# Pruning of cross-engine waits judged redundant in the pipelined transformer layer, with the output store's completion wait moved onto the sync queue

A Trainium2 kernel in raw Bass, reviewed for correctness before it was run.

## The reference

~~~python
import numpy as np
import jax
import jax.numpy as jnp
def _softmax(x, axis=-1):
    return jax.nn.softmax(x, axis=axis)
def _gelu(x):
    return jax.nn.gelu(x, approximate=True)
def _silu(x):
    return jax.nn.silu(x)
def _sigmoid(x):
    return jax.nn.sigmoid(x)
def _layernorm(x, axis=-1, eps=1e-05):
    m = jnp.mean(x, axis=axis, keepdims=True)
    v = jnp.var(x, axis=axis, keepdims=True)
    return (x - m) / jnp.sqrt(v + eps)
def _scatter_add(tgt, idx, src, axis=0):
    return tgt.at[idx].add(src)
def _segment_sum(src, seg, n):
    return jax.ops.segment_sum(src, seg, n)
kernel_name = 'mk_seq_preln_d1_jaxref_r8_1d0f19'
def setup_inputs(seed: int=0):
    np.random.seed(seed)
    _w = jnp.asarray
    def _L0_attn_setup():
        import jax, jax.numpy as jnp
        import numpy as np
        B, T, D, H = (2, 256, 128, 16)
        DH = D // H
        ROPE_BASE = 10000.0
        def _rope(Xh, cos, sin):
            x0 = Xh[..., 0::2]
            x1 = Xh[..., 1::2]
            r0 = cos * x0 - sin * x1
            r1 = sin * x0 + cos * x1
            return jnp.stack((r0, r1), axis=-1).reshape(Xh.shape)
        key = jax.random.key(seed)
        ks = jax.random.split(key, 5)
        s = 1.0 / np.sqrt(D)
        return {'X': jax.random.normal(ks[0], (B, T, D), dtype=jnp.float32), 'W_q': jax.random.normal(ks[1], (D, D), dtype=jnp.float32) * s, 'W_k': jax.random.normal(ks[2], (D, D), dtype=jnp.float32) * s, 'W_v': jax.random.normal(ks[3], (D, D), dtype=jnp.float32) * s, 'W_o': jax.random.normal(ks[4], (D, D), dtype=jnp.float32) * s}
    _L0_attn_in = _L0_attn_setup()
    def _L0_ffn_setup():
        import jax, jax.numpy as jnp
        import numpy as np
        DIM = 128
        HIDDEN = 384
        SCALE = 1.0 / 127.0
        def _dequant(w_int, dtype):
            return w_int.astype(dtype) * jnp.asarray(SCALE, dtype)
        key = jax.random.key(seed)
        k_x, k_g, k_u, k_d = jax.random.split(key, 4)
        x = jax.random.normal(k_x, (4, 256, DIM), dtype=jnp.float32)
        w_gate = jax.random.randint(k_g, (HIDDEN, DIM), -127, 128, dtype=jnp.int32)
        w_up = jax.random.randint(k_u, (HIDDEN, DIM), -127, 128, dtype=jnp.int32)
        w_down = jax.random.randint(k_d, (DIM, HIDDEN), -127, 128, dtype=jnp.int32)
        return {'x': x, 'w_gate': w_gate, 'w_up': w_up, 'w_down': w_down}
    _L0_ffn_in = _L0_ffn_setup()
    _d = {'L0_attn_X': _L0_attn_in['X'], 'L0_attn_W_q': _L0_attn_in['W_q'], 'L0_attn_W_k': _L0_attn_in['W_k'], 'L0_attn_W_v': _L0_attn_in['W_v'], 'L0_attn_W_o': _L0_attn_in['W_o'], 'L0_ffn_w_gate': _L0_ffn_in['w_gate'], 'L0_ffn_w_up': _L0_ffn_in['w_up'], 'L0_ffn_w_down': _L0_ffn_in['w_down']}
    _x0 = _d['L0_attn_X']
    _d['L0_attn_X'] = jax.random.normal(jax.random.fold_in(jax.random.key(seed), 1), (4, 512, 128), dtype=_x0.dtype)
    del _x0
    return _d
def reference(L0_attn_X, L0_attn_W_q, L0_attn_W_k, L0_attn_W_v, L0_attn_W_o, L0_ffn_w_gate, L0_ffn_w_up, L0_ffn_w_down):
    def _L0_attn_ref(X, W_q, W_k, W_v, W_o):
        import jax, jax.numpy as jnp
        import numpy as np
        B, T, D, H = (2, 256, 128, 16)
        DH = D // H
        ROPE_BASE = 10000.0
        def _rope(Xh, cos, sin):
            x0 = Xh[..., 0::2]
            x1 = Xh[..., 1::2]
            r0 = cos * x0 - sin * x1
            r1 = sin * x0 + cos * x1
            return jnp.stack((r0, r1), axis=-1).reshape(Xh.shape)
        b, t, d = X.shape
        Q = X @ W_q.T
        K = X @ W_k.T
        V = X @ W_v.T
        Qh = Q.reshape(b, t, H, DH).transpose(0, 2, 1, 3)
        Kh = K.reshape(b, t, H, DH).transpose(0, 2, 1, 3)
        Vh = V.reshape(b, t, H, DH).transpose(0, 2, 1, 3)
        theta = ROPE_BASE ** (-2.0 * jnp.arange(DH // 2, dtype=jnp.float32) / DH)
        pos = jnp.arange(t, dtype=jnp.float32)
        angles = pos[:, None] * theta[None, :]
        cos = jnp.cos(angles).astype(Qh.dtype)
        sin = jnp.sin(angles).astype(Qh.dtype)
        Qr = _rope(Qh, cos, sin)
        Kr = _rope(Kh, cos, sin)
        scores = jnp.einsum('bhqd,bhkd->bhqk', Qr, Kr) * DH ** (-0.5)
        causal = jnp.triu(jnp.ones((t, t), dtype=bool), 1)
        neg = jnp.finfo(scores.dtype).min
        scores = jnp.where(causal[None, None], neg, scores)
        pattern = jax.nn.softmax(scores, axis=-1)
        heads = jnp.einsum('bhqk,bhkd->bhqd', pattern, Vh)
        out = heads.transpose(0, 2, 1, 3).reshape(b, t, d)
        return out @ W_o.T
    def _L0_ffn_ref(x, w_gate, w_up, w_down):
        import jax, jax.numpy as jnp
        import numpy as np
        DIM = 128
        HIDDEN = 384
        SCALE = 1.0 / 127.0
        def _dequant(w_int, dtype):
            return w_int.astype(dtype) * jnp.asarray(SCALE, dtype)
        wg = _dequant(w_gate, x.dtype)
        wu = _dequant(w_up, x.dtype)
        wd = _dequant(w_down, x.dtype)
        gate = jnp.einsum('bsd,hd->bsh', x, wg)
        up = jnp.einsum('bsd,hd->bsh', x, wu)
        h = jax.nn.silu(gate) * up
        return jnp.einsum('bsh,dh->bsd', h, wd)
    x = L0_attn_X
    x = x + _L0_attn_ref(_layernorm(x, axis=-1), L0_attn_W_q, L0_attn_W_k, L0_attn_W_v, L0_attn_W_o)
    x = x + _L0_ffn_ref(_layernorm(x, axis=-1), L0_ffn_w_gate, L0_ffn_w_up, L0_ffn_w_down)
    return x
_drawn_inputs = setup_inputs
def setup_inputs(seed=0):
    import zlib
    import numpy as np
    out = dict(_drawn_inputs(seed))
    spreads = {}
    factors = {}
    for name, (base, spread) in spreads.items():
        noise = np.random.default_rng([zlib.crc32(name.encode()), seed]).standard_normal(out[name].shape)
        drawn = base * np.exp(spread * noise) if base else spread * noise
        out[name] = jnp.asarray(drawn.astype(out[name].dtype))
    for name, factor in factors.items():
        out[name] = (out[name] * factor).astype(out[name].dtype)
    return out
~~~

## The kernel before

This version passed the check below.

~~~python
from contextlib import ExitStack
import concourse.bass as bass
from concourse import mybir
B, T, D = 4, 512, 128
H, DH = 16, 8
P = 128
NB = T // P
HID = 384
NC = HID // P
UH = 4
G = H // UH
EPS = 1e-5
SCALE = float(DH) ** -0.5
W_SCALE = 1.0 / 127.0
MASKED = -1e30
Q_PART = [0, 0, 0, 1, 1, 2]
K_PART = [0, 1, 2, 0, 1, 0]
TERMS = len(Q_PART)
XR = TERMS * DH
MR = 3
NAT = [(3, a, 1) for a in range(4)] + [(2, a, 1) for a in range(4)] + [(1, 0, 2), (1, 2, 2), (0, 0, 4)]
STS = ([[(a, 0, 0)] for a in range(4)] + [[(a, 1, 0), (a, 3, 384)] for a in range(4)]
       + [[(2 * p, 2, 0), (2 * p + 1, 2, 256)] for p in range(2)])
PLACE = {(a, kb): (n, c) for n, pieces in enumerate(STS) for a, kb, c in pieces}
NN, NS = len(NAT), len(STS)
POS = 14
ST_AT = 4
PV_AT = {3: 0, 5: 1, 7: 3, 9: 2}
def layer_kernel(nc, X_d, WqT, WqsT, WkT, WksT, WvT, WoT, WgT, WuT, WdT, cos_d, sin_d, ident_d, mask_d, out_d):
    F32, BF16, I32 = mybir.dt.float32, mybir.dt.bfloat16, mybir.dt.int32
    ALU, ACT, AX = mybir.AluOpType, mybir.ActivationFunctionType, mybir.AxisListType
    x_v = X_d.rearrange("b (i p) d -> b p i d", p=P)
    out_v = out_d.rearrange("b (i p) d -> b p i d", p=P)
    q_scr = nc.dram_tensor("q_scr", [B, XR + MR, H, T], BF16, kind="Internal").ap()
    k_scr = nc.dram_tensor("k_scr", [B, XR, H, T], BF16, kind="Internal").ap()
    ctx = ExitStack()
    with ctx:
        def sb(name, shape, dt=F32):
            return ctx.enter_context(nc.sbuf_tensor(name, shape, dt))
        def sem(name):
            return ctx.enter_context(nc.semaphore(name))
        def bank(name):
            return ctx.enter_context(nc.psum_tensor(name, [P, T], F32))
        x_sb = sb("x_sb", [P, B * NB, D])
        w_proj = sb("w_proj", [P, 6, D])
        w_int = sb("w_int", [P, 3, HID], I32)
        w_ffn = sb("w_ffn", [P, 3, HID])
        cos, sin = sb("cos", [P, T]), sb("sin", [P, T])
        ident, ident16 = sb("ident", [P, P]), sb("ident16", [P, P], BF16)
        mask, mask16 = sb("mask", [P, P]), sb("mask16", [P, P], BF16)
        minus = sb("minus", [P, T], BF16)
        qx, kx = sb("qx", [P, H, T], BF16), sb("kx", [P, H, T], BF16)
        stats, mean_var, rstd = sb("stats", [P, NB, 6]), sb("mean_var", [P, NB, 2]), sb("rstd", [P, NB])
        stats2, mean_var2, rstd2 = sb("stats2", [P, NB, 6]), sb("mean_var2", [P, NB, 2]), sb("rstd2", [P, NB])
        power = sb("power", [P, NB])
        xn, xnT = sb("xn", [P, NB, D]), sb("xnT", [P, T])
        rot = sb("rot", [P, 4, T])
        rest = sb("rest", [P, 2, T])
        parts = sb("parts", [P, 2, 3, T], BF16)
        v_nat = sb("v_nat", [P, NB, D])
        v_aug = sb("v_aug", [P, NB, H, 32])
        m_row = sb("m_row", [P, UH * NB])
        m_rest = sb("m_rest", [P, UH * NB])
        m_parts = sb("m_parts", [P, 3, UH * NB], BF16)
        mT = sb("mT", [3 * UH * NB, P], BF16)
        pT = sb("pT", [P, 2, NS, T])
        o_sb = sb("o_sb", [P, 2, T])
        denom = sb("denom", [P, NB, 8])
        o_nat, oT = sb("o_nat", [P, NB, D]), sb("oT", [P, T])
        x2, xn2, xn2T = sb("x2", [P, NB, D]), sb("xn2", [P, NB, D]), sb("xn2T", [P, T])
        th, gated = sb("th", [P, T]), sb("gated", [P, T])
        hT = sb("hT", [P, NC, T])
        nat_b = [bank("nat0"), bank("nat1")]
        st_b = [bank("st0"), bank("st1")]
        o_b = [bank("o0"), bank("o1")]
        m_b = [bank("misc0"), bank("misc1")]
        x0_in, x_in, w_in, wi_in = sem("x0_in"), sem("x_in"), sem("w_in"), sem("wi_in")
        c_in, zero_w = sem("c_in"), sem("zero_w")
        ones_in, scr_q, scr_k = sem("ones_in"), sem("scr_q"), sem("scr_k")
        pair_in = [sem("pair0_in"), sem("pair1_in")]
        m_in = [sem("m_in0"), sem("m_in1")]
        stored = sem("stored")
        nat_done, st_done, pv_done, mt_done = sem("nat_done"), sem("st_done"), sem("pv_done"), sem("mt_done")
        xt_done, proj_done, ot_done, ont_done = sem("xt_done"), sem("proj_done"), sem("ot_done"), sem("ont_done")
        wo_done, x2t_done, gu_done, down_done = sem("wo_done"), sem("x2t_done"), sem("gu_done"), sem("down_done")
        max_done, rot_done, const_done = sem("max_done"), sem("rot_done"), sem("const_done")
        ln1, ln2, xn_done, xn2_done = sem("ln1"), sem("ln2"), sem("xn_done"), sem("xn2_done")
        denom_done, onat_done, x2_done = sem("denom_done"), sem("onat_done"), sem("x2_done")
        gated_done, h_done, y_done = sem("gated_done"), sem("h_done"), sem("y_done")
        exp_done, mtc_done, xtc_done, vc_done = sem("exp_done"), sem("mtc_done"), sem("xtc_done"), sem("vc_done")
        oc_done, ontc_done, x2tc_done, tanh_done = sem("oc_done"), sem("ontc_done"), sem("x2tc_done"), sem("tanh_done")
        clear_done, mp, mask_done = sem("clear_done"), sem("mp"), sem("mask_done")
        split, va_done, rs1_done, rs2_done = sem("split"), sem("va_done"), sem("rs1_done"), sem("rs2_done")
        MASKS = 5
        MP, SPLIT = 4, 5
        block = ctx.enter_context(nc.Block())
        @block.tensor
        def _(pe):
            def nat_step(u, g, i):
                j, a0, n = NAT[i]
                w = P * (j + 1)
                out = nat_b[(i + g * NN) % 2]
                pe.wait_ge(max_done, u * NN + i - 1) if not (isinstance(u, int) and u * NN + i < 2) else None
                o3 = out[:, 0:n * w].rearrange("p (a k) -> p a k", a=n)
                pe.matmul(o3[:, :, P * j:w], ident16[:, :],
                          mask16[:, :].unsqueeze(1).broadcast_to([P, n, P]) if n > 1 else mask16[:, :].unsqueeze(1),
                          start=True, stop=False, skip_group_check=True)
                for a in range(n):
                    h = UH * g + a0 + a
                    mm = pe.matmul(o3[:, a, :], qx[:, h, P * j:P * j + P], kx[:, h, 0:w],
                                   start=False, stop=True, skip_group_check=True)
                mm.then_inc(nat_done, 1)
            def st_step(u, b, g, i):
                if i == 0:
                    pe.wait_ge(m_in[g % 2], 16 * (G // 2 * b + g // 2 + 1))
                if not (isinstance(u, int) and u * NS + i < 2):
                    pe.wait_ge(exp_done, u * NS + i - 1)
                for a, kb, c in STS[i]:
                    h = UH * g + a
                    mm = pe.matmul(st_b[i % 2][:, c:c + T - P * kb], kx[:, h, P * kb:P * kb + P],
                                   qx[:, h, P * kb:T], start=True, stop=True)
                mm.then_inc(st_done, 1)
            def pv_step(u, g, kb, b, first):
                need = {0: 1, 1: 3, 3: 3, 2: 5}[kb]
                pe.wait_ge(mask_done, u * MASKS + need)
                if kb == 0 and g == 0:
                    pe.wait_ge(va_done, b + 1)
                if kb == 0 and g % 2 == 0 and not first:
                    pe.wait_ge(oc_done, 2 * b + g // 2 - 1)
                for a in range(UH):
                    n, c = PLACE[a, kb]
                    mm = pe.matmul(o_b[g // 2][32 * a:32 * a + 32, P * kb:T], v_aug[:, kb, UH * g + a, :],
                                   pT[:, g % 2, n, c:c + T - P * kb],
                                   start=(g % 2 == 0 and kb == 0), stop=(g % 2 == 1 and kb == 2),
                                   skip_group_check=True)
                if kb == 2:
                    mm.then_inc(pv_done, 1)
            def max_T(u):
                n = MP * (u + 1) if isinstance(u, int) else pe.to_reg(MP * (u + 1))
                pe.wait_ge(const_done, 1)
                pe.wait_ge(mp, n)
                pe.transpose(m_b[0][0:3 * UH * NB, 0:P // 2].bitcast(BF16),
                             m_parts[:, :, :].rearrange("p c m -> p (c m)"), ident16[:, :]).then_inc(mt_done, 1)
            def four_T(out, src, done):
                for i in range(NB):
                    mm = pe.transpose(out[:, P * i:P * i + P], src(i), ident[:, :])
                mm.then_inc(done, 1)
            def xn_T(b):
                pe.wait_ge(xn_done, b + 1)
                four_T(m_b[1], lambda i: xn[:, i, :], xt_done)
            def project(b, n):
                if n == 0:
                    pe.wait_ge(xtc_done, b + 1)
                if n < 4:
                    pe.matmul(m_b[n % 2][:, :], w_proj[:, n, :], xnT[:, :], start=True, stop=True).then_inc(proj_done, 1)
                else:
                    for i in range(NB):
                        mm = pe.matmul(m_b[0][:, P * i:P * i + P], xnT[:, P * i:P * i + P], w_proj[:, 4, :],
                                       start=True, stop=True)
                    mm.then_inc(proj_done, 1)
            def o_T(b, t):
                pe.wait_ge(oc_done, 2 * b + t + 1)
                four_T(m_b[1], lambda i: o_sb[:, t, P * i:P * i + P], ot_done)
            def on_T(b):
                pe.wait_ge(onat_done, 2 * b + 2)
                four_T(m_b[0], lambda i: o_nat[:, i, :], ont_done)
            def w_o(b):
                pe.wait_ge(ontc_done, b + 1)
                for i in range(NB):
                    mm = pe.matmul(m_b[1][:, P * i:P * i + P], oT[:, P * i:P * i + P], w_proj[:, 5, :],
                                   start=True, stop=True)
                mm.then_inc(wo_done, 1)
            def xn2_T(b):
                pe.wait_ge(xn2_done, b + 1)
                four_T(m_b[1], lambda i: xn2[:, i, :], x2t_done)
            def gate_up(b, c):
                if c == 0:
                    pe.wait_ge(x2tc_done, b + 1)
                else:
                    pe.wait_ge(h_done, NC * b + c)
                for n in range(2):
                    pe.matmul(m_b[n][:, :], w_ffn[:, n, P * c:P * c + P], xn2T[:, :],
                              start=True, stop=True).then_inc(gu_done, 1)
            def down(b):
                pe.wait_ge(h_done, NC * b + NC)
                for i in range(NB):
                    for c in range(NC):
                        mm = pe.matmul(m_b[0][:, P * i:P * i + P], hT[:, c, P * i:P * i + P],
                                       w_ffn[:, 2, P * c:P * c + P], start=(c == 0), stop=(c == NC - 1))
                mm.then_inc(down_done, 1)
            def body(b, first, last):
                for g in range(G):
                    u = b * G + g
                    for p in range(POS):
                        if p < NN and not (last and g == G - 1):
                            ng = (g + 1) % G
                            nb_ = b + 1 if g == G - 1 else b
                            if p == 0 and ng % 2 == 0:
                                pe.wait_ge(pair_in[ng // 2], 32 * (nb_ + 1))
                            nat_step(u + 1, ng, p)
                        if p in PV_AT and not (first and g == 0):
                            pv_step(u - 1, (g - 1) % G, PV_AT[p], b - 1 if g == 0 else b,
                                    first if g else False)
                        if p == 1:
                            if g == 0 and not first:
                                pe.wait_ge(mtc_done, u)
                                pe.wait_ge(y_done, b - 1)
                            if g == 1 and not last:
                                pe.wait_ge(rot_done, 4 * (b + 1) + 3)
                            if g == 1 and last:
                                pe.wait_ge(mtc_done, u)
                            if g == 2 and not last:
                                pe.wait_ge(vc_done, b + 2)
                            if g == 2 and last:
                                pe.wait_ge(ontc_done, b)
                            if g == 3 and not first:
                                pe.wait_ge(h_done, NC * (b - 1) + 2)
                            if g == 3 and first:
                                pe.wait_ge(mtc_done, u)
                            max_T(u)
                        if g == 0 and not last:
                            if p == 3:
                                if not first:
                                    pe.wait_ge(h_done, NC * (b - 1))
                                xn_T(b + 1)
                            if p == 5:
                                pe.wait_ge(mtc_done, u + 1)
                                project(b + 1, 0)
                            if p == 6:
                                project(b + 1, 1)
                            if p == 8:
                                pe.wait_ge(rot_done, 4 * (b + 1) + 1)
                                project(b + 1, 2)
                            if p == 9:
                                pe.wait_ge(rot_done, 4 * (b + 1) + 2)
                                project(b + 1, 3)
                        if g == 0 and not first and p == 12:
                            if last:
                                pe.wait_ge(h_done, NC * (b - 1))
                            else:
                                pe.wait_ge(rot_done, 4 * (b + 1) + 4)
                            o_T(b - 1, 0)
                        if g == 1 and not first:
                            if p == 3:
                                pe.wait_ge(onat_done, 2 * (b - 1) + 1)
                                o_T(b - 1, 1)
                            if p == 6:
                                pe.wait_ge(mtc_done, u + 1)
                                on_T(b - 1)
                            if p == 9:
                                w_o(b - 1)
                        if g == 1 and not last and p == 11:
                            if first:
                                pe.wait_ge(mtc_done, u + 1)
                            else:
                                pe.wait_ge(ontc_done, b)
                            project(b + 1, 4)
                        if g == 2 and not first:
                            if p == 4:
                                xn2_T(b - 1)
                            if p == 6:
                                pe.wait_ge(mtc_done, u + 1)
                                gate_up(b - 1, 0)
                            if p == 10:
                                gate_up(b - 1, 1)
                        if g == 3 and not first:
                            if p == 4:
                                pe.wait_ge(mtc_done, u + 1)
                                gate_up(b - 1, 2)
                            if p == 9:
                                down(b - 1)
                        if p >= ST_AT:
                            st_step(u, b, g, p - ST_AT)
            pe.wait_ge(const_done, 2)
            xn_T(0)
            pe.wait_ge(w_in, 16 * 6)
            project(0, 0)
            project(0, 1)
            pe.wait_ge(rot_done, 1)
            project(0, 2)
            pe.wait_ge(rot_done, 2)
            project(0, 3)
            pe.wait_ge(rot_done, 3)
            project(0, 4)
            pe.wait_ge(ones_in, 32)
            pe.wait_ge(pair_in[0], 32)
            for i in range(NN):
                nat_step(0, 0, i)
            pe.wait_ge(vc_done, 1)
            pe.wait_ge(rot_done, 4)
            pe.wait_ge(const_done, 3)
            body(0, True, False)
            with pe.Fori(1, B - 1) as b:
                body(b, False, False)
            body(B - 1, False, True)
            for kb in (0, 1, 3, 2):
                pv_step(B * G - 1, G - 1, kb, B - 1, False)
            pe.wait_ge(h_done, NC * (B - 1))
            o_T(B - 1, 0)
            pe.wait_ge(onat_done, 2 * B - 1)
            o_T(B - 1, 1)
            pe.wait_ge(y_done, B - 1)
            on_T(B - 1)
            w_o(B - 1)
            xn2_T(B - 1)
            for c in range(NC):
                gate_up(B - 1, c)
            down(B - 1)
        @block.vector
        def _(dve):
            def row_max(u, g, i):
                j, a0, n = NAT[i]
                w = P * (j + 1)
                dve.wait_ge(nat_done, u * NN + i + 1)
                if i == 0 and not (isinstance(u, int) and u == 0):
                    dve.wait_ge(mp, MP * u)
                dve.reduce_max(m_row[:, NB * a0 + j:NB * (a0 + n - 1) + j + 1:NB],
                               nat_b[(i + g * NN) % 2][:, 0:n * w].rearrange("p (a k) -> p a k", a=n),
                               AX.X).then_inc(max_done, 1)
            def moments(b, src, st, mv, step):
                for i in range(NB):
                    last = dve.bn_stats(st[:, i, :], src(i))
                last.then_inc(step, 1)
                n = 2 * b + 1 if isinstance(b, int) else dve.to_reg(2 * b + 1)
                dve.wait_ge(x0_in, 16)
                dve.wait_ge(step, n)
                for i in range(NB):
                    last = dve.bn_aggr(mv[:, i, :], st[:, i, :])
                last.then_inc(step, 1)
            def centre(b, src, mv, rs, dst, rstd_done, done):
                dve.wait_ge(rstd_done, 2 * b + 2)
                for i in range(NB):
                    last = dve.tensor_scalar(dst[:, i, :], src(i), mv[:, i, 0:1], rs[:, i:i + 1],
                                             ALU.subtract, ALU.mult)
                last.then_inc(done, 1)
            xs = x_sb[:, :, :].rearrange("p (b i) d -> p b i d", b=B)
            def moments1(b):
                moments(b, lambda i: xs[:, b, i, :], stats, mean_var, ln1)
            def centre1(b):
                if not (isinstance(b, int) and b == 0):
                    dve.wait_ge(xt_done, b)
                centre(b, lambda i: xs[:, b, i, :], mean_var, rstd, xn, rs1_done, xn_done)
            def moments2(b):
                moments(b, lambda i: x2[:, i, :], stats2, mean_var2, ln2)
            def centre2(b):
                centre(b, lambda i: x2[:, i, :], mean_var2, rstd2, xn2, rs2_done, xn2_done)
            def rotate(b, n):
                dve.wait_ge(proj_done, 5 * b + n + 1)
                if n % 2 == 0 and not (isinstance(b, int) and b == 0):
                    dve.wait_ge(split, SPLIT * (2 * (b - 1) + n // 2) + 1)
                dve.tensor_tensor(rot[:, n, :], m_b[n % 2][:, :], (cos if n % 2 == 0 else sin)[:, :],
                                  ALU.mult).then_inc(rot_done, 1)
            def normalise(b, t):
                dve.wait_ge(ot_done, 2 * b + t + 1)
                if t == 0 and not (isinstance(b, int) and b == 0):
                    dve.wait_ge(ont_done, b)
                o4 = m_b[1][:, :].rearrange("p (i a s e) -> p i a s e", i=NB, a=UH, s=2)
                dn = denom[:, :, :].rearrange("p i (a s) -> p i a s", s=2)
                dve.reciprocal(dn, o4[:, :, :, :, DH]).then_inc(denom_done, 1)
                dve.wait_ge(denom_done, 2 * b + t + 1)
                on = o_nat[:, :, :].rearrange("p i (t s a e) -> p i t s a e", t=2, s=2, a=UH)
                for s in range(2):
                    last = dve.tensor_tensor(on[:, :, t, s, :, :], o4[:, :, :, s, 0:DH],
                                             dn[:, :, :, s].unsqueeze(3).broadcast_to([P, NB, UH, DH]), ALU.mult)
                last.then_inc(onat_done, 1)
            def add_x(b):
                dve.wait_ge(wo_done, b + 1)
                if not (isinstance(b, int) and b == 0):
                    dve.wait_ge(stored, 16 * b)
                xs = x_sb[:, :, :].rearrange("p (b n) d -> p b (n d)", b=B)
                dve.tensor_tensor(x2[:, :, :].rearrange("p i d -> p (i d)"), m_b[1][:, :], xs[:, b, :],
                                  ALU.add).then_inc(x2_done, 1)
                dve.wait_ge(x2_done, b + 1)
            def hidden(b, c):
                dve.wait_ge(tanh_done, NC * b + c + 1)
                if not (isinstance(b, int) and b == 0) and c == 0:
                    dve.wait_ge(down_done, b)
                dve.scalar_tensor_tensor(gated[:, :], th[:, :], 1.0, m_b[0][:, :], ALU.add,
                                         ALU.mult).then_inc(gated_done, 1)
                dve.wait_ge(gated_done, NC * b + c + 1)
                dve.wait_ge(gu_done, 2 * (NC * b + c) + 2)
                dve.scalar_tensor_tensor(hT[:, c, :], gated[:, :], 0.5, m_b[1][:, :], ALU.mult,
                                         ALU.mult).then_inc(h_done, 1)
            def add_y(b):
                dve.wait_ge(down_done, b + 1)
                x2f = x2[:, :, :].rearrange("p i d -> p (i d)")
                dve.tensor_tensor(x2f, m_b[0][:, :], x2f, ALU.add).then_inc(y_done, 1)
            def body(b, first, last):
                for g in range(G):
                    u = b * G + g
                    for p in range(POS):
                        if p < NN and not (last and g == G - 1):
                            row_max(u + 1, (g + 1) % G, p)
                        if g == 0 and not last:
                            if p == 0:
                                moments1(b + 1)
                            if p == 2:
                                centre1(b + 1)
                            if p in (5, 6, 8, 9):
                                rotate(b + 1, (5, 6, 8, 9).index(p))
                        if g == 0 and p == 12 and not first:
                            normalise(b - 1, 0)
                        if g == 1 and not first:
                            if p == 3:
                                normalise(b - 1, 1)
                            if p == 9:
                                add_x(b - 1)
                                moments2(b - 1)
                        if g == 2 and not first and p == 3:
                            centre2(b - 1)
                        if g == 2 and not first and p in (6, 10):
                            hidden(b - 1, (6, 10).index(p))
                        if g == 3 and not first:
                            if p == 4:
                                hidden(b - 1, 2)
                            if p == 9:
                                add_y(b - 1)
            dve.wait_ge(x0_in, 16)
            moments1(0)
            centre1(0)
            dve.wait_ge(c_in, 64)
            dve.tensor_copy(ident16[:, :], ident[:, :]).then_inc(const_done, 1)
            dve.tensor_copy(mask16[:, :], mask[:, :]).then_inc(const_done, 1)
            for n in range(4):
                rotate(0, n)
            dve.wait_ge(wi_in, 16 * 3)
            dve.tensor_scalar(w_ffn[:, :, :], w_int[:, :, :], W_SCALE, None, ALU.mult).then_inc(const_done, 1)
            dve.wait_ge(x_in, 16 * (B - 1))
            for i in range(NN):
                row_max(0, 0, i)
            body(0, True, False)
            with dve.Fori(1, B - 1) as b:
                body(b, False, False)
            body(B - 1, False, True)
            normalise(B - 1, 0)
            normalise(B - 1, 1)
            add_x(B - 1)
            moments2(B - 1)
            centre2(B - 1)
            for c in range(NC):
                hidden(B - 1, c)
            add_y(B - 1)
        @block.scalar
        def _(act):
            def exp_step(u, g, i):
                act.wait_ge(st_done, u * NS + i + 1)
                if i == 0 and not (isinstance(u, int) and u < 2):
                    act.wait_ge(pv_done, u - 1)
                w = 512
                act.activation(pT[:, g % 2, i, 0:w], st_b[i % 2][:, 0:w], ACT.Exp, scale=SCALE).then_inc(exp_done, 1)
            def copy_out(dst, src, wait, n, done):
                act.wait_ge(wait, n)
                act.activation(dst, src, ACT.Copy).then_inc(done, 1)
            def max_rows(u, b, g):
                if not (isinstance(u, int) and u == 0):
                    act.wait_ge(m_in[(g - 1) % 2], 16 * (G // 2 * b + (g + 1) // 2))
                copy_out(mT[:, :], m_b[0][0:3 * UH * NB, 0:P // 2].bitcast(BF16), mt_done, u + 1, mtc_done)
            def xn_T(b):
                if not (isinstance(b, int) and b == 0):
                    act.wait_ge(proj_done, 5 * b)
                copy_out(xnT[:, :], m_b[1][:, :], xt_done, b + 1, xtc_done)
            def v_copy(b):
                if not (isinstance(b, int) and b == 0):
                    act.wait_ge(va_done, b)
                copy_out(v_nat[:, :, :].rearrange("p i d -> p (i d)"), m_b[0][:, :], proj_done, 5 * b + 5, vc_done)
            def o_copy(b, t):
                if not (isinstance(b, int) and b == 0):
                    act.wait_ge(ot_done, 2 * (b - 1) + t + 1)
                copy_out(o_sb[:, t, :], o_b[t][:, :], pv_done, G * b + 2 * t + 2, oc_done)
            def on_T(b):
                copy_out(oT[:, :], m_b[0][:, :], ont_done, b + 1, ontc_done)
            def xn2_T(b):
                copy_out(xn2T[:, :], m_b[1][:, :], x2t_done, b + 1, x2tc_done)
            def tanh(b, c):
                act.wait_ge(gu_done, 2 * (NC * b + c) + 1)
                if not (isinstance(b, int) and b == 0 and c == 0):
                    act.wait_ge(gated_done, NC * b + c)
                act.activation(th[:, :], m_b[0][:, :], ACT.Tanh, scale=0.5).then_inc(tanh_done, 1)
            def body(b, first, last):
                for g in range(G):
                    u = b * G + g
                    for p in range(POS):
                        if p == 0 and g == 3:
                            o_copy(b, 0)
                        if p == 1:
                            max_rows(u, b, g)
                        if g == 0 and not last and p == 3:
                            xn_T(b + 1)
                        if g == 0 and not first and p == 9:
                            o_copy(b - 1, 1)
                        if g == 1 and not first and p == 6:
                            on_T(b - 1)
                        if g == 1 and not last and p == 11:
                            v_copy(b + 1)
                        if g == 2 and not first:
                            if p == 4:
                                xn2_T(b - 1)
                            if p in (6, 10):
                                tanh(b - 1, (6, 10).index(p))
                        if g == 3 and not first and p == 4:
                            tanh(b - 1, 2)
                        if p >= ST_AT:
                            exp_step(u, g, p - ST_AT)
            xn_T(0)
            v_copy(0)
            body(0, True, False)
            with act.Fori(1, B - 1) as b:
                body(b, False, False)
            body(B - 1, False, True)
            o_copy(B - 1, 1)
            on_T(B - 1)
            xn2_T(B - 1)
            for c in range(NC):
                tanh(B - 1, c)
        @block.gpsimd
        def _(pool):
            def wait(signal, n):
                if not isinstance(n, int):
                    n = pool.to_reg(n)
                    pool.wait_ge(clear_done, 1)
                pool.wait_ge(signal, n)
            def split_max(u):
                wait(max_done, NN * (u + 1))
                if not (isinstance(u, int) and u == 0):
                    wait(mt_done, u)
                pool.tensor_copy(m_parts[:, 0, :], m_row[:, :]).then_inc(mp, 1)
                wait(mp, MP * u + 1)
                pool.tensor_tensor(m_rest[:, :], m_row[:, :], m_parts[:, 0, :], ALU.subtract).then_inc(mp, 1)
                wait(mp, MP * u + 2)
                pool.tensor_copy(m_parts[:, 1, :], m_rest[:, :]).then_inc(mp, 1)
                wait(mp, MP * u + 3)
                pool.tensor_tensor(m_parts[:, 2, :], m_rest[:, :], m_parts[:, 1, :], ALU.subtract).then_inc(mp, 1)
            def causal(u, g, n):
                lo, hi, cols, need = [(0, 4, [0], 4), (4, 8, [0, 384], 8), (8, 10, [0, 256], 10)][n]
                wait(exp_done, NS * u + need)
                for c in cols:
                    v = pT[:, g % 2, lo:hi, c:c + P]
                    pool.affine_select(out=v, in_=v, compare_op=ALU.is_ge, fill=0.0, base=0,
                                       pattern=[[0, hi - lo], [1, P]], channel_multiplier=-1).then_inc(mask_done, 1)
            def lay_values(b, first):
                wait(vc_done, b + 1)
                if not first:
                    wait(pv_done, G * b)
                va = v_aug[:, :, :, :].rearrange("p k (t s a) e -> p (k t) s a e", t=2, s=2)
                vn = v_nat[:, :, :].rearrange("p k (t s a e) -> p (k t) s a e", t=2, s=2, a=UH)
                for s in range(2):
                    last = pool.tensor_copy(va[:, :, s, :, 16 * s:16 * s + DH], vn[:, :, s, :, :])
                last.then_inc(va_done, 1)
            def split_rot(b, w):
                n = SPLIT * (2 * b + w)
                q = rest[:, w, :]
                wait(rot_done, 4 * b + 2 * w + 2)
                if not (isinstance(b, int) and b == 0):
                    wait((scr_q, scr_k)[w], 16 * TERMS * b)
                pool.tensor_tensor(q, rot[:, 2 * w, :], rot[:, 2 * w + 1, :], ALU.add).then_inc(split, 1)
                wait(split, n + 1)
                pool.tensor_copy(parts[:, w, 0, :], q).then_inc(split, 1)
                wait(split, n + 2)
                pool.tensor_tensor(q, q, parts[:, w, 0, :], ALU.subtract).then_inc(split, 1)
                wait(split, n + 3)
                pool.tensor_copy(parts[:, w, 1, :], q).then_inc(split, 1)
                wait(split, n + 4)
                pool.tensor_tensor(parts[:, w, 2, :], q, parts[:, w, 1, :], ALU.subtract).then_inc(split, 1)
            def root(b, mv, rs, step, done):
                wait(step, 2 * b + 2)
                pool.tensor_scalar(rs[:, :], mv[:, :, 1], EPS, None, ALU.add).then_inc(done, 1)
                wait(done, 2 * b + 1)
                pool.tensor_tensor(rs[:, :], rs[:, :], power[:, :], ALU.pow).then_inc(done, 1)
            def root1(b):
                if not (isinstance(b, int) and b == 0):
                    wait(xn_done, b)
                root(b, mean_var, rstd, ln1, rs1_done)
            def root2(b):
                root(b, mean_var2, rstd2, ln2, rs2_done)
            def body(b, first, last):
                for g in range(G):
                    u = b * G + g
                    if g == 0 and not last:
                        root1(b + 1)
                    if g == 2 and not first:
                        root2(b - 1)
                    causal(u, g, 0)
                    if not (last and g == G - 1):
                        split_max(u + 1)
                    if g == 1 and not last:
                        split_rot(b + 1, 1)
                    causal(u, g, 1)
                    causal(u, g, 2)
                    if g == 0:
                        lay_values(b, first)
                        if not last:
                            split_rot(b + 1, 0)
            pool.memset(minus[:, :], -1.0).then_inc(clear_done, 1)
            pool.memset(power[:, :], -0.5).then_inc(clear_done, 1)
            pool.memset(kx[:, :, :].rearrange("p h t -> p (h t)").bitcast(F32), 0.0).then_inc(clear_done, 1)
            pool.memset(qx[:, :, :].rearrange("p h t -> p (h t)").bitcast(F32), 0.0).then_inc(clear_done, 1)
            wait(clear_done, 4)
            root1(0)
            split_rot(0, 0)
            split_rot(0, 1)
            pool.memset(v_aug[:, :, :, :], 0.0).then_inc(clear_done, 1)
            wait(clear_done, 5)
            va = v_aug[:, :, :, :].rearrange("p k (t s a) e -> p (k t) s a e", t=2, s=2)
            for s in range(2):
                last = pool.memset(va[:, :, s, :, 16 * s + DH:16 * s + DH + 1], 1.0)
            last.then_inc(clear_done, 1)
            split_max(0)
            body(0, True, False)
            with pool.Fori(1, B - 1) as b:
                body(b, False, False)
            body(B - 1, False, True)
            root2(B - 1)
        @block.sync
        def _(sp):
            def scratch(b, w):
                sp.wait_ge(split, SPLIT * (2 * b + w + 1))
                scr, part, done = ((q_scr, Q_PART, scr_q), (k_scr, K_PART, scr_k))[w]
                for t in range(TERMS):
                    sp.dma_start(scr[b, DH * t:DH * t + DH].rearrange("i h c -> h i c"),
                                 parts[:, w, part[t], :]).then_inc(done, 16)
            def load_pair(b, t):
                if not (isinstance(b, int) and b == 0):
                    sp.wait_ge(st_done, NS * (G * (b - 1) + 2 * t + 2))
                sp.wait_ge(scr_q, 16 * TERMS * (b + 1))
                sp.wait_ge(scr_k, 16 * TERMS * (b + 1))
                sp.dma_start(qx[0:XR + MR, 8 * t:8 * t + 8, :], q_scr[b, :, 8 * t:8 * t + 8, :]).then_inc(pair_in[t], 16)
                sp.dma_start(kx[0:XR, 8 * t:8 * t + 8, :], k_scr[b, :, 8 * t:8 * t + 8, :]).then_inc(pair_in[t], 16)
            def max_rows(u, g):
                sp.wait_ge(mtc_done, u + 1)
                sp.dma_start(qx[XR:XR + MR, UH * g:UH * g + UH, :], mT[:, :]).then_inc(m_in[g % 2], 16)
            def store(b):
                sp.wait_ge(y_done, b + 1)
                sp.dma_start(out_v[b], x2[:, :, :]).then_inc(stored, 16)
            def body(b, first, last):
                for g in range(G):
                    max_rows(b * G + g, g)
                    if g == 0 and not first:
                        load_pair(b, 1)
                    if g == 1 and not last:
                        scratch(b + 1, 0)
                    if g == 2 and not last:
                        scratch(b + 1, 1)
                        load_pair(b + 1, 0)
                    if g == 3 and not first:
                        store(b - 1)
            sp.dma_start(x_sb[:, 0:NB, :], x_v[0]).then_inc(x0_in, 16)
            for dst, src in ((ident, ident_d), (mask, mask_d), (cos, cos_d), (sin, sin_d)):
                sp.dma_start(dst[:, :], src).then_inc(c_in, 16)
            for n, src in enumerate((WqT, WqsT, WkT, WksT, WvT, WoT)):
                sp.dma_start(w_proj[:, n, :], src).then_inc(w_in, 16)
            sp.dma_start(w_int[:, 0, :], WgT).then_inc(wi_in, 16)
            sp.dma_start(w_int[:, 1, :], WuT).then_inc(wi_in, 16)
            sp.dma_start(w_int[:, 2, :].rearrange("p (c d) -> p c d", c=NC),
                         WdT.rearrange("(c p) d -> p c d", p=P)).then_inc(wi_in, 16)
            for b in range(1, B):
                sp.dma_start(x_sb[:, NB * b:NB * b + NB, :], x_v[b]).then_inc(x_in, 16)
            sp.wait_ge(clear_done, 4)
            sp.dma_start(kx[XR:XR + MR, 0:8, :], minus[0:24, :]).then_inc(ones_in, 16)
            sp.dma_start(kx[XR:XR + MR, 8:16, :], minus[0:24, :]).then_inc(ones_in, 16)
            for b in range(B):
                sp.dma_start(q_scr[b, XR:XR + MR], qx[64:64 + MR, :, :]).then_inc(zero_w, 16)
            sp.wait_ge(zero_w, 16 * B)
            scratch(0, 0)
            scratch(0, 1)
            load_pair(0, 0)
            load_pair(0, 1)
            body(0, True, False)
            with sp.Fori(1, B - 1) as b:
                body(b, False, False)
            body(B - 1, False, True)
            store(B - 1)
            sp.wait_ge(stored, 16 * B)
def kernel(**inputs):
    import numpy as np
    import concourse.bacc as bacc
    from concourse import mybir as mb
    from concourse.bass_utils import run_bass_kernel_spmd as run
    def turned(name, order=None):
        w = np.asarray(inputs[name])
        return np.ascontiguousarray((w if order is None else w[order]).T)
    swap = np.arange(D) ^ 1
    arrays = {
        "x": np.ascontiguousarray(inputs["L0_attn_X"]),
        "wq": turned("L0_attn_W_q"), "wqs": turned("L0_attn_W_q", swap),
        "wk": turned("L0_attn_W_k"), "wks": turned("L0_attn_W_k", swap),
        "wv": turned("L0_attn_W_v"), "wo": turned("L0_attn_W_o"),
        "wg": turned("L0_ffn_w_gate"), "wu": turned("L0_ffn_w_up"), "wd": turned("L0_ffn_w_down"),
    }
    theta = np.float32(10000.0) ** (np.float32(-2.0) * np.arange(DH // 2, dtype=np.float32) / np.float32(DH))
    angle = np.arange(T, dtype=np.float32)[None, :] * theta.astype(np.float32)[:, None]
    row = (np.arange(D) % DH) // 2
    sign = np.where(np.arange(D) % 2 == 0, -1.0, 1.0).astype(np.float32)[:, None]
    arrays["cos"] = np.cos(angle)[row].astype(np.float32)
    arrays["sin"] = (np.sin(angle)[row] * sign).astype(np.float32)
    arrays["ident"] = np.eye(P, dtype=np.float32)
    arrays["mask"] = np.triu(np.full((P, P), MASKED, np.float32), 1)
    nc = bacc.Bacc("TRN2", target_bir_lowering=False, num_devices=1)
    args = [nc.dram_tensor(f"in_{n}", a.shape, mb.dt.from_np(a.dtype), kind="ExternalInput").ap()
            for n, a in arrays.items()]
    args.append(nc.dram_tensor("out_0", (B, T, D), mb.dt.float32, kind="ExternalOutput").ap())
    layer_kernel(nc, *args)
    r = run(nc, [{f"in_{n}": a for n, a in arrays.items()}], core_ids=[0])
    return r.results[0]["out_0"]
~~~

## The change

The change drops waits on the tensor, vector and scalar engines whose condition is meant to follow already from another wait or from program order. This shortens the instruction streams of the software-pipelined layer. The reuse of `x2` is no longer guarded by a vector-engine wait on `stored`. Instead `store` waits for its own DMA on the sync queue, so later sync work carries that completion to the other engines and the final wait at the kernel's end is folded in.

~~~diff
--- before.py
+++ after.py
@@ -203,9 +203,8 @@
                                     first if g else False)
                         if p == 1:
                             if g == 0 and not first:
                                 pe.wait_ge(mtc_done, u)
-                                pe.wait_ge(y_done, b - 1)
                             if g == 1 and not last:
                                 pe.wait_ge(rot_done, 4 * (b + 1) + 3)
                             if g == 1 and last:
                                 pe.wait_ge(mtc_done, u)
@@ -219,10 +218,8 @@
                                 pe.wait_ge(mtc_done, u)
                             max_T(u)
                         if g == 0 and not last:
                             if p == 3:
-                                if not first:
-                                    pe.wait_ge(h_done, NC * (b - 1))
                                 xn_T(b + 1)
                             if p == 5:
                                 pe.wait_ge(mtc_done, u + 1)
                                 project(b + 1, 0)
@@ -351,10 +348,8 @@
                 dve.tensor_tensor(rot[:, n, :], m_b[n % 2][:, :], (cos if n % 2 == 0 else sin)[:, :],
                                   ALU.mult).then_inc(rot_done, 1)
             def normalise(b, t):
                 dve.wait_ge(ot_done, 2 * b + t + 1)
-                if t == 0 and not (isinstance(b, int) and b == 0):
-                    dve.wait_ge(ont_done, b)
                 o4 = m_b[1][:, :].rearrange("p (i a s e) -> p i a s e", i=NB, a=UH, s=2)
                 dn = denom[:, :, :].rearrange("p i (a s) -> p i a s", s=2)
                 dve.reciprocal(dn, o4[:, :, :, :, DH]).then_inc(denom_done, 1)
                 dve.wait_ge(denom_done, 2 * b + t + 1)
@@ -364,18 +359,14 @@
                                              dn[:, :, :, s].unsqueeze(3).broadcast_to([P, NB, UH, DH]), ALU.mult)
                 last.then_inc(onat_done, 1)
             def add_x(b):
                 dve.wait_ge(wo_done, b + 1)
-                if not (isinstance(b, int) and b == 0):
-                    dve.wait_ge(stored, 16 * b)
                 xs = x_sb[:, :, :].rearrange("p (b n) d -> p b (n d)", b=B)
                 dve.tensor_tensor(x2[:, :, :].rearrange("p i d -> p (i d)"), m_b[1][:, :], xs[:, b, :],
                                   ALU.add).then_inc(x2_done, 1)
                 dve.wait_ge(x2_done, b + 1)
             def hidden(b, c):
                 dve.wait_ge(tanh_done, NC * b + c + 1)
-                if not (isinstance(b, int) and b == 0) and c == 0:
-                    dve.wait_ge(down_done, b)
                 dve.scalar_tensor_tensor(gated[:, :], th[:, :], 1.0, m_b[0][:, :], ALU.add,
                                          ALU.mult).then_inc(gated_done, 1)
                 dve.wait_ge(gated_done, NC * b + c + 1)
                 dve.wait_ge(gu_done, 2 * (NC * b + c) + 2)
@@ -463,19 +454,15 @@
                 if not (isinstance(b, int) and b == 0):
                     act.wait_ge(va_done, b)
                 copy_out(v_nat[:, :, :].rearrange("p i d -> p (i d)"), m_b[0][:, :], proj_done, 5 * b + 5, vc_done)
             def o_copy(b, t):
-                if not (isinstance(b, int) and b == 0):
-                    act.wait_ge(ot_done, 2 * (b - 1) + t + 1)
                 copy_out(o_sb[:, t, :], o_b[t][:, :], pv_done, G * b + 2 * t + 2, oc_done)
             def on_T(b):
                 copy_out(oT[:, :], m_b[0][:, :], ont_done, b + 1, ontc_done)
             def xn2_T(b):
                 copy_out(xn2T[:, :], m_b[1][:, :], x2t_done, b + 1, x2tc_done)
             def tanh(b, c):
                 act.wait_ge(gu_done, 2 * (NC * b + c) + 1)
-                if not (isinstance(b, int) and b == 0 and c == 0):
-                    act.wait_ge(gated_done, NC * b + c)
                 act.activation(th[:, :], m_b[0][:, :], ACT.Tanh, scale=0.5).then_inc(tanh_done, 1)
             def body(b, first, last):
                 for g in range(G):
                     u = b * G + g
@@ -630,8 +617,9 @@
                 sp.dma_start(qx[XR:XR + MR, UH * g:UH * g + UH, :], mT[:, :]).then_inc(m_in[g % 2], 16)
             def store(b):
                 sp.wait_ge(y_done, b + 1)
                 sp.dma_start(out_v[b], x2[:, :, :]).then_inc(stored, 16)
+                sp.wait_ge(stored, 16 * (b + 1))
             def body(b, first, last):
                 for g in range(G):
                     max_rows(b * G + g, g)
                     if g == 0 and not first:
@@ -668,9 +656,8 @@
             with sp.Fori(1, B - 1) as b:
                 body(b, False, False)
             body(B - 1, False, True)
             store(B - 1)
-            sp.wait_ge(stored, 16 * B)
 def kernel(**inputs):
     import numpy as np
     import concourse.bacc as bacc
     from concourse import mybir as mb
~~~

## The check

The check is the build for the chip, then a run in the instruction-level simulator with its race detector on. The run must end, and the outputs must be finite and agree with the reference within bounds. The ways it can end:

A. it passes
B. a data race: two accesses to the same memory (SBUF, PSUM or DRAM) that nothing orders, a PSUM bank conflict among them
C. a semaphore race: a wait that different increments can meet, or an increment or clear that is not ordered with a wait and can change what the wait sees
D. deadlock or hang: instructions wait on each other for ever, whether the build finds the cycle, the simulator stops, or the run times out
E. NaN or inf turns up in an output or on the way
F. wrong values: finite, but they differ from the reference by more than the check allows
G. a read of memory that was never written or still holds another tile's data, or an access out of bounds
H. the build refuses the kernel: no space, an operand or instruction that the hardware rules do not allow, or a check of the builder such as low-precision accumulation
I. the chip stops the program with an error

## The review, before the run

Each removed wait needs a surviving chain from the old reader to the new writer. Here NN = 11, B = 4, G = 4, and the loop runs b = 1, 2 between the peeled bodies 0 and 3. In-order completion within an engine is already relied on throughout, for example `last.then_inc(step, 1)` covering four instructions.

**PE, `y_done` before `max_T` at g = 0 (bank `m_b[0]`).** The old reader is `add_y(b-2)`, at p = 9 of g = 3 in body b-1. `row_max(4b, 0, 10)` follows it on DVE. `split_max(4b)` waits for `max_done` ≥ 11(4b+1), and `max_T` waits for `mp` from it. Closed.

**PE, `h_done` before `xn_T(b+1)` (bank `m_b[1]`).** The old reader is `hidden(b-2, 2)`. PE itself waited `h_done` ≥ NC*(b-1) inside `down(b-2)`. Closed.

**DVE, `ont_done` in `normalise(b, 0)` (`o_nat`).** The old reader is `on_T(b-1)` on PE, followed by `w_o(b-1)`. DVE took `dve.wait_ge(wo_done, b)` in `add_x(b-1)`, which precedes this write, in the tail as well. Closed.

**DVE, `down_done` in `hidden(b, 0)` (`hT`).** `add_y(b-1)` waited `down_done` ≥ b earlier on the same engine. Closed.

**ACT, `ot_done` in `o_copy` (`o_sb`).**
- `o_copy(b,0)` waits `pv_done` ≥ 4b+2, raised in body b, g = 2, after `o_T(b-1,0)` at g = 0.
- `o_copy(b,1)` waits for 4b+4, raised after `o_T(b-1,1)`.
- Both closed by PE order.

**ACT, `gated_done` in `tanh` (`th`).** `gate_up(b,c)` waits `h_done` ≥ NC*b+c for c > 0. For c = 0, PE passed `down(b-1)` first. `tanh` waits on `gu_done`. Closed.

**DVE, `stored` in `add_x(b)` (`x2`).** This place deserves the least trust. `add_x(b)` overwrites `x2`, which the DMA of `store(b-1)` reads. The new `sp.wait_ge(stored, 16 * (b + 1))` stops only SP, so SP must afterwards issue something that reaches DVE.

- For b = 1 and 2 it does. `store(b-1)` is at g = 3 of body b. SP then runs `max_rows(4(b+1), 0)` in the next body, whose DMA raises `m_in[0]`. PE waits for that in `st_step` at i = 0, later issues `w_o(b)`, and `add_x(b)` waits on `wo_done`. The chain is complete.
- For b = 3 it does not. SP's body(3), g = 3 issues `max_rows(15, 3)` before `store(2)`. After `store(2)` and its wait, SP has only `store(3)`, which itself waits `y_done` ≥ 4. No SP action after `stored` = 48 signals PE, ACT, DVE or Pool.
- On DVE, `add_y(2)` raises `y_done` to 3 and releases the store. DVE then goes through `normalise(3,0)`, `normalise(3,1)` and `add_x(3)`, gated by `ot_done`, `denom_done` and `wo_done`.
- PE's tail waits on `mask_done`, `h_done`, `oc_done`, `onat_done`, `y_done` ≥ B-1 and `ontc_done`. `y_done` = 3 says the data was ready to store, not that it was read.

So the DMA read of `x2` for batch 2 and the DVE write of `x2` for batch 3 have no ordering path. The old `dve.wait_ge(stored, 48)` was the only edge. Tail work probably outlasts the transfer of about 256 KiB, so values may come out right. A detector that follows semaphore order should still report it.

**Semaphores and termination.** `stored` gets 16 per batch, and each store is waited before the next, so no two increments mix. The last wait is still 64. The added SP wait depends only on its own DMA, so it cannot close a cycle. Its operand is an ordinary loop expression like the other SP waits.

**Rest.** Shapes, dtypes, PSUM accumulation flags, initialisation and numerics are untouched.

Chances: A 7%, B 88%, C 1%, D 1%, E 0.5%, F 1%, G 0.5%, H 0.5%, I 0.5%.

Forecast: B.

## The result

The version failed with a data race.

~~~text
RaceCondition: Single-core race (core 0)
WRITE(x2) without proper synchronization with prior op READ(x2) that updates stored to 48, but this WRITE only waited on stored >= 32. The prior op is SDMA packets on HWDGE queue of SP (qSPDynamicHW) engines 0,1,2,3,4,5,6,7,8,9,10,11,12,13,14,15 (#105 on engine 0).
Prior Instruction I-3550 :  SP DMACopy wait:S[y_done]>=3 out=[dt.float32@out_0_set+131072:[[128, 128], [16384, 4], [1, 128]]] in=[dt.float32@x2_set:[[512, 128], [128, 4], [1, 128]]] queue=qSPDynamicHW mode=Copy oob_is_err=True cce_op=AluOpType.bypass single_packet=False ant_dge_precooked=True  update:S[stored]+=16
Current Instruction I-2283 : DVE TensorTensor wait:S[wo_done]>=4 out=[dt.float32@x2_set:[[512, 128], [1, 512]]] in=[dt.float32@misc1_set:[[512, 128], [1, 512]], dt.float32@x_sb_set+1536:[[2048, 128], [1, 512]]] op=AluOpType.add  update:S[x2_done]++1
~~~

## The repair

A later version passed the same check. Against the failing version:

~~~diff
--- before.py
+++ after.py
@@ -425,6 +425,7 @@
             body(B - 1, False, True)
             normalise(B - 1, 0)
             normalise(B - 1, 1)
+            dve.wait_ge(stored, 16 * (B - 1))
             add_x(B - 1)
             moments2(B - 1)
             centre2(B - 1)
@@ -618,7 +619,9 @@
             def store(b):
                 sp.wait_ge(y_done, b + 1)
                 sp.dma_start(out_v[b], x2[:, :, :]).then_inc(stored, 16)
-                sp.wait_ge(stored, 16 * (b + 1))
+                n = 16 * (b + 1) if isinstance(b, int) else sp.to_reg(16 * (b + 1))
+                sp.wait_ge(zero_w, 16 * B)
+                sp.wait_ge(stored, n)
             def body(b, first, last):
                 for g in range(G):
                     max_rows(b * G + g, g)
~~~

## Which parts matter

Each of these was run through the same check:

- only the part of the repair at lines 428 to 428 (from `add_x(B - 1)`) of the failing version: passed the check
- only the part of the repair at lines 621 to 621 (from `sp.wait_ge(stored, 16 * (b + 1))`) of the failing version: failed with a data race, as before

## Why

`x2` is a single buffer. `add_x(b)` writes it on DVE, `add_y(b)` updates it in place, and `store(b)` reads it by DMA after `y_done` reaches b+1. `add_x(b)` must therefore not start before the DMA of `store(b-1)` has finished reading.

Before the change that edge was `dve.wait_ge(stored, 16 * b)` inside `add_x`. The change removed it and put `sp.wait_ge(stored, 16 * (b + 1))` after the DMA in `store`. The new wait holds SP only. It protects DVE only if SP afterwards does something on which DVE comes to depend.

For b = 1 and 2 that happens:
- `store(b-1)` stands at g = 3 of body b, and SP's next act is `max_rows` at g = 0 of body b+1.
- That DMA raises `m_in[0]`, and PE's `st_step` waits for it: 16·5 = 80 in body 2, 16·7 = 112 in body 3.
- PE issues `w_o(b)` later, at g = 1, p = 9, and `add_x(b)` waits on `wo_done`.

For b = 3 the chain is missing. SP's last `max_rows`, for u = 15, comes before `store(2)` in body 3. After `store(2)` and its wait, SP issues only `store(3)`, and the `stored` increment of that DMA is waited on by SP alone. DVE raised `y_done` to 3 in `add_y(2)` and goes on to `add_x(3)`, whose write of `x2` itself waits only for `wo_done` ≥ 4.

The message matches. The DMA that reads `x2` writes from `out_0_set+131072`, which is 2·512·128, so it is batch 2's store; its completion takes `stored` to 48. The write reads `x_sb_set+1536`, which is 3·4·128, and waits `wo_done` ≥ 4, so it is `add_x(3)`. The reported "only waited on stored >= 32" fits the `m_in[0]` chain: SP passed `stored` ≥ 32 in `store(1)`, in the loop trip b = 2, and then issued `max_rows(12, 0)`.

The cure is `dve.wait_ge(stored, 16 * (B - 1))` before the last `add_x(B - 1)`. It makes DVE wait for 48, the completion of batch 2's store. Alone it passed. It orders the real accesses and does not merely quiet the checker. It adds no cycle, because `store(2)` needs `y_done` ≥ 3, which DVE raised earlier in its own program order.

The other part, the `to_reg` operand and `sp.wait_ge(zero_w, 16 * B)` in `store`, has nothing to do with the race: alone it failed as before, and the version without it passed. SP had already waited for `zero_w` in its prologue, so that wait adds no order to `x2`.

The other removed waits, on `y_done`, `h_done`, `ont_done`, `down_done`, `ot_done`, `gated_done` and the final `stored`, stay removed in the passing versions. The check therefore passed without these lines; the final `stored` ≥ 64 is still waited for inside `store(B - 1)`.

The evidence does not settle why the SP edit was made. Nor does it show what happens if the SP wait in `store` is dropped while only the new DVE wait is kept (not run).

## On a chip

It could do harm: the Trainium skill's page "DMA: Bandwidth & Descriptors" gives the completion semaphore as the ordering a kernel author has for DMAs, and in this code nothing makes the last `add_x` wait for the store before it, so a slow store of batch 2 could send out `x2` values already overwritten for batch 3, without an error. Whether the tail's work on PE and DVE always outlasts the transfer is not shown, so on a chip the fault may stay hidden.

## The review in hindsight

The review named the race, the buffer, the trip and the right letter. The deciding step was to ask what SP does after its new wait, separately for each b, rather than to accept that a wait on `stored` exists somewhere. For b = 1 and 2 it followed the path through `m_in[0]`, `st_step` and `wo_done` to the end. For b = 3 it placed the last `max_rows` before `store(2)` and found that "No SP action after `stored` = 48 signals PE, ACT, DVE or Pool."

Its verdict that the remaining removed waits were closed is borne out, since the version with only the DVE wait restored passed. So is its remark that the loop operand of the SP wait was an ordinary one: that version keeps the operand as it was. No real flaw shows. The guess that tail work outlasts the transfer was marked as a probability and stays unsettled.

## What to carry to other kernels

When a completion wait moves from the engine that reuses a buffer to the engine that issued the DMA, follow the path from the new waiter back to the reusing engine for every trip. The last, peeled trip is one place where it can break, because the waiter may have no later work that signals anyone. A wait holds back only the later work of its own engine and what waits, directly or through other engines, on that later work.
